# A change to a kernel

A Trainium2 kernel in raw Bass. Each change is traced through the code before it is run; then its result is given, and at the end why.

## The inputs

From the reference program:

~~~python
kernel_name = 'mk_sandwich_d1_jaxref_r8_5be1b3'
~~~

The reference program's inputs, by name, type and shape:

~~~text
L0_attn_hidden_states: float32 [2, 2048, 256]
L0_attn_ln_w: float32 [256]
L0_attn_ln_b: float32 [256]
L0_attn_W_in: float32 [256, 1288]
L0_attn_dt_bias: float32 [8]
L0_attn_A_log: float32 [8]
L0_attn_D: float32 [8]
L0_attn_norm_w: float32 [512]
L0_attn_W_out: float32 [512, 256]
L0_attn_fc1_w: float32 [256, 1024]
L0_attn_fc1_b: float32 [1024]
L0_attn_fc2_w: float32 [1024, 256]
L0_attn_fc2_b: float32 [256]
L0_ffn_gate_w: float32 [8, 256]
L0_ffn_w1: float32 [8, 176, 256]
L0_ffn_w2: float32 [8, 176, 256]
L0_ffn_w3: float32 [8, 256, 176]
L0_ffn_sw1: float32 [352, 256]
L0_ffn_sw2: float32 [352, 256]
L0_ffn_sw3: float32 [256, 352]
~~~

## The kernel

This version passes the check below. Parts that the changes do not touch are left out, as marked.

~~~python
from contextlib import ExitStack
import numpy as np
# ... lines 3 to 8 stand in the diff
ALU = mybir.AluOpType
ACT = mybir.ActivationFunctionType
AX_X = mybir.AxisListType.X
P = 128
DM = 256
KD = DM // P
NH, HD, NG, JH = 8, 64, 2, 4
DI = NH * HD
XB = NG * HD
INTER = 1024
KF = INTER // P
CH = 4
TB = CH * P
NE, EI = 8, 176
NX = NE + 2
EK = EI // 2
EPS = 1e-5
XBD = 2 * XB + NH
# ... lines 27 to 32 stand in the diff
    def __init__(self, eng, sem, per):
        self.eng, self.sem, self.per, self.base, self.n = eng, sem, per, 0, 0
    def start(self, base):
        self.base, self.n = base, 0
    def link(self, ins, carry=None):
        self.n += 1
        ins.then_inc(self.sem, 1)
        self.eng.wait_ge(self.sem, self.base + self.n)
        if carry is not None:
            self.eng.sem_inc(carry, 1)
    def mark(self, ins):
        self.n += 1
        ins.then_inc(self.sem, 1)
    def wait(self, carry=None):
        self.eng.wait_ge(self.sem, self.base + self.n)
        if carry is not None:
            self.eng.sem_inc(carry, 1)
    def end(self):
# ... lines 51 to 57 stand in the diff
    W12N = w12.shape[1]
    HT = NT // 2
    SJ = slot_tiles(x.shape[0])
# ... lines 61 to 63 left out
    with ExitStack() as ctx:
        def sb(name, shape, dt=F32):
            return ctx.enter_context(nc.sbuf_tensor(name, shape, dt))
        def bank(name):
            return ctx.enter_context(nc.psum_tensor(name, [P, 512], F32))
# ... lines 69 to 81 stand in the diff
        ident_b = sb("ident_b", [P, P], BF16)
        ident4 = sb("ident4", [P, CH, P])
        nhalf = sb("nhalf", [P, CH])
# ... lines 85 to 89 left out
        st1 = sb("st1", [P, CH, 6])
        mvb = sb("mvb", [P, CH, 2])
        mv1 = sb("mv1", [P, NT + CH, 2])
        rs1 = sb("rs1", [P, NT + CH])
# ... lines 94 to 99 stand in the diff
        sz = sb("sz", [P, CH, DI])
        mid = sb("mid", [P, 2 * KF * TB])
# ... lines 102 to 108 left out
        L = mid[:, KF * TB:].rearrange("p (h t) -> p h t", h=NH)
        xdt = sb("xdt", [P, 2, DI])
# ... lines 111 to 116 stand in the diff
        t3 = sb("t3", [P, DI])
        yg = sb("yg", [P, DI])
# ... lines 119 to 121 left out
        ub = sb("ub", [P, DM])
        o = sb("o", [P, DM])
# ... lines 124 to 133 stand in the diff
        xsT = Mf[:, DM:3 * DM].rearrange("p (a k t) -> p a k t", a=2, k=KD)
        heT = Mf[0:EK, 3 * DM:5 * DM].rearrange("p (a k t) -> p a k t", a=2, k=2)
# ... lines 136 to 142 stand in the diff
        acc = behind[:, 8 * DM:12 * DM].rearrange("p (u b d) -> p u b d", u=2, b=2)
        fT = [hsT, cT]
        RT = [sz[:].rearrange("p c d -> p (c d)")[:, q * NT * NE:(q + 1) * NT * NE] for q in range(8)]
# ... lines 146 to 161 stand in the diff
        OB = [W[0], O]
        YO = [O, Y]
        s_x, s_cs, s_rw, s_sel, s_win = sem("s_x"), sem("s_cs"), sem("s_rw"), sem("s_sel"), sem("s_win")
# ... lines 165 to 173 stand in the diff
        z_done, pt_done, cum_done, fc1_done = sem("z_done"), sem("pt_done"), sem("cum_done"), sem("fc1_done")
        bc_done, g_done, inter_done, inc_done = sem("bc_done"), sem("g_done"), sem("inter_done"), sem("inc_done")
        y_done, yt_done, o_done = sem("y_done"), sem("yt_done"), sem("o_done")
        st_ready, rs_ready, v_ready, hst_ready = sem("st_ready"), sem("rs_ready"), sem("v_ready"), sem("hst_ready")
# ... lines 178 to 181 left out
        gelu_ready, scan_done, m_ready = sem("gelu_ready"), sem("scan_done"), sem("m_ready")
# ... lines 183 to 187 left out
        zf_ready, s_zero, vf_ready, lg_done, lg_ready = sem("zf_ready"), sem("s_zero"), sem("vf_ready"), sem("lg_done"), sem("lg_ready")
# ... lines 189 to 195 stand in the diff
        phase = []
        for ph in "bde":
            phase.append({n: sem(f"{n}_{ph}") for n in (
                "xt_done", "xt_ready", "h12_done", "silu_ready", "he_ready", "het_done", "het_ready",
                "y_done", "y_used") + {"b": ("xf_ready",), "d": (), "e": ("xf_ready", "step")}[ph]})
        s_load = [sem(f"s_load{k}") for k in range(4)]
# ... lines 202 to 207 left out
        GATE = 2 * EI
# ... lines 209 to 215 left out
        def _(sp):
            sp.dma_start(cs[:], cst).then_inc(s_cs, 16)
            sp.dma_start(xa[:, 0:CH, :], x_d[:, 0:CH, :]).then_inc(s_x, 16)
            sp.wait_ge(s_x, 16)
            with sp.Fori(1, NB) as i:
                sp.dma_start(xa[:, bass.ts(i, CH), :], x_d[:, bass.ts(i, CH), :]).then_inc(s_x, 16)
                sp.wait_ge(s_x, i * 16 + 16)
                sp.sem_inc(carry, 1)
            sp.dma_start(xa[:, NT:NT + CH, :], x_d[:, 0:CH, :]).then_inc(s_x, 16)
            sp.wait_ge(zf_ready, 1)
            zr = SLOTS // P
# ... lines 227 to 232 stand in the diff
                sp.dma_start(xl[:, q, :], xs_dram[q * P:(q + 1) * P, :]).then_inc(s_load[q], 16)
            with sp.Fori(0, SJ // 4) as j:
                for q in range(4):
                    sp.wait_ge(D["xt_done"], j * 4 + q + 1)
                    sp.dma_start(xl[:, q, :], xs_d[:, bass.ds(j * 4 + q + 4, 1), :].rearrange("p s d -> p (s d)")).then_inc(s_load[q], 16)
                for q in range(4):
                    sp.wait_ge(D["y_used"], j * 4 + q + 3)
                    sp.dma_start(eo_d[:, bass.ds(j * 4 + q, 1), :].rearrange("p s d -> p (s d)"), ob[:, q, :]).then_inc(s_store[q], 16)
# ... lines 241 to 248 left out
        def _(pe):
            def x_to_v(k, bk):
                for c in range(CH):
                    mm = pe.transpose(bk[:, c * P:(c + 1) * P], v[:, c, k * P:(k + 1) * P], ident)
                mm.then_inc(vt_done, 1)
# ... lines 254 to 261 left out
            def yT(i, c):
                pe.wait_ge(ygn_ready, i * 4 + c + 1)
                bk = X[0] if c < 3 else W[2]
                for k in range(DI // P):
                    mm = pe.transpose(bk[:, k * P:(k + 1) * P], ygn[:, k * P:(k + 1) * P], ident)
                mm.then_inc(yt_done, 1)
            def out_proj(i, c):
                pe.wait_ge(ynt_ready, i * 4 + c + 1)
                for k in range(DI // P):
                    mm = pe.matmul(OB[c % 2][:, 0:DM], ynT[:, k, :], wout_s[:, k, :], start=False, stop=(k == DI // P - 1))
                mm.then_inc(o_done, 1)
# ... lines 273 to 290 stand in the diff
            xbd_of(0, 1)
            ct_of(0, 0)
            with pe.Fori(0, NB) as i:
# ... lines 294 to 299 stand in the diff
                    ct_of(i, j)
# ... lines 301 to 304 left out
                for c in range(CH):
# ... lines 306 to 316 stand in the diff
                            mm = pe.transpose(ptb[0:3 * NH, q * P:(q + 1) * P], parts[:, q, :, :].rearrange("p a h -> p (a h)"), ident_b[:])
# ... lines 318 to 323 left out
                pe.wait_ge(s_fc1, 16)
                for f in range(KF):
                    if f < 3:
# ... lines 327 to 336 stand in the diff
                        pe.wait_ge(pwd_ready, i * 3 + 3)
                    if f >= 2:
                        pe.wait_ge(scan_done, i * 8 + f - 1)
                    pe.matmul(X[(f + 1) % 2][:, :], sel_b[:, f, :], partsT[:, :, :].rearrange("p c t -> p (c t)"),
# ... lines 341 to 348 stand in the diff
                        pe.wait_ge(s_reset, i + 1)
# ... lines 350 to 359 left out
                    for g in range(NG):
                        mm = pe.matmul(X[1][g * HD:(g + 1) * HD, 0:JH * HD],
# ... lines 362 to 368 stand in the diff
                        pe.wait_ge(t2_done, i * 4 + c)
                    for h, at in ((0, 0), (1, 1), (2, 2), (3, 3), (7, 6), (6, 5), (5, 4), (4, None)):
# ... lines 371 to 374 left out
                    if c == CH - 1:
# ... lines 376 to 388 stand in the diff
                        mm = pe.matmul(OB[c % 2][:, 0:DM], gT[:, k, c * P:(c + 1) * P], fc2_s[:, k, :],
                                       start=(k == 0), stop=False)
                pe.wait_ge(hst_ready, i * 2 + 4)
# ... lines 392 to 397 left out
            def turn_block(n):
                pe.wait_ge(vf_ready, n * 4 + 4)
                for k in range(KD):
                    for c in range(CH):
                        mm = pe.transpose(X[1 - k][:, c * P:(c + 1) * P], v[:, c, k * P:(k + 1) * P], ident)
                    mm.then_inc(ft_done, 1)
            def router(n, u):
                pe.wait_ge(ft_ready, n * 2 + 2)
# ... lines 406 to 415 stand in the diff
                    turn_block(i * 2 + u + 1)
                    router(i * 2 + u, u)
            pe.wait_ge(ft_ready, (NB - 2) * 2 + 2)
# ... lines 419 to 464 left out
            def ranks():
                pe.wait_ge(mm_ready, 1)
                pe.matmul(Y[:, 0:NT * NE], cs[:, C_INCL:C_INCL + P], RT[7], start=True, stop=True).then_inc(rk_done, 1)
                pe.matmul(W[2][:, 0:NT * NE], cs[:, C_ONES:C_ONES + P], RT[7], start=True, stop=True).then_inc(rk_done, 1)
            def banks_free(S_, tiles, firsts):
                pe.wait_ge(S_["he_ready"], firsts)
                pe.wait_ge(S_["het_ready"], firsts - 1)
# ... lines 472 to 477 stand in the diff
            def expert_of(n):
                return pe.value_load(eid[0:1, bass.ds(n, 1)], min_val=0, max_val=NE - 1)
# ... lines 480 to 482 left out
            pe.wait_ge(s_load[0], 16)
            for q in range(3):
                pe.wait_ge(s_load[q], 16)
# ... lines 486 to 490 left out
                if q == 2:
# ... lines 492 to 506 stand in the diff
                    for k in range(2):
# ... lines 508 to 515 left out
            pe.wait_ge(D["xt_ready"], SJ + 3)
# ... lines 517 to 523 stand in the diff
                    dve.bn_stats(st1[:, c, :], xa[:, n * CH + c, :]).then_inc(dve_st, 1)
                dve.wait_ge(dve_st, n * 4 + 4)
                dve.sem_inc(carry, 1)
                for c in range(CH):
# ... lines 528 to 533 stand in the diff
                for c in range(CH):
                    dve.tensor_scalar(v[:, c, :], xa[:, n * CH + c, :], mv1[:, n * CH + c, 0:1], nw[:, 5, c:c + 1],
# ... lines 536 to 542 stand in the diff
                dve.tensor_copy(ident4[:, c, :], ident).then_inc(dve_init, 1)
            dve.memset(S[:], 0.0).then_inc(dve_init, 1)
            dve.memset(partsT[:, :, 0:1], 0.0).then_inc(dve_init, 1)
            dve.wait_ge(aneg_ready, 1)
            dve.tensor_scalar(a_neg[:], a_neg[:], -1.0, None, ALU.mult).then_inc(dve_init, 1)
# ... lines 548 to 556 stand in the diff
                dve.tensor_copy(xbd[:, c, :], X[c % 2][:, 0:XBD]).then_inc(xb_ready, 1)
# ... lines 558 to 565 stand in the diff
                for c in range(2, CH):
# ... lines 567 to 596 left out
                dve.wait_ge(pt_done, i + 1)
# ... lines 598 to 608 stand in the diff
                def mask(c, g):
# ... lines 610 to 615 stand in the diff
                                      W[(2 * c + g) % 2 + 1][:, :].rearrange("p (h t) -> p h t", h=JH),
                                      L[:, g * JH:(g + 1) * JH, c * P:(c + 1) * P], ALU.mult).then_inc(m_ready, 1)
                def finish_a(c):
# ... lines 619 to 623 left out
                    dve.tensor_tensor(o[:], OB[c % 2][:, 0:DM], ub[:], ALU.add).then_inc(o_used, 1)
                    dve.wait_ge(o_used, i * 4 + c + 1)
                    ch.link(dve.bn_stats(st3[:], o[:]), carry)
                    dve.bn_aggr(mv3[:], st3[:]).then_inc(st3_ready, 1)
                def finish_b(c):
                    t = i * CH + c
# ... lines 630 to 635 stand in the diff
                    dve.wait_ge(inter_done, i * 4 + c + 1)
# ... lines 637 to 646 left out
                    for g in range(NG):
                        q = slice(g * HD, (g + 1) * HD)
                        dve.tensor_tensor(S[q, :, g * HD:(g + 1) * HD], S[q, :, g * HD:(g + 1) * HD],
                                          X[1][q, 0:JH * HD].rearrange("p (j d) -> p j d", j=JH),
                                          ALU.add).then_inc(s_ready, 1)
# ... lines 652 to 655 left out
                    dve.tensor_tensor(t2[:], t1[:], Y[:, :], ALU.add).then_inc(t2_done, 1)
                    if c > 0:
                        finish_a(c - 1)
# ... lines 659 to 708 stand in the diff
            x_to_xf(B, HT, 1, 0)
            dve.wait_ge(lg_done, NB)
            dve.tensor_copy(RT[0], W[0][:, 0:NT * NE]).then_inc(lg_ready, 1)
# ... lines 712 to 755 left out
            link(dve.tensor_tensor(te(POSA), te(Y[:, 0:NT * NE]), OFF.rearrange("p (e t) -> p t e", e=NE), ALU.add))
# ... lines 757 to 763 stand in the diff
                                          iota[:, 0:SJ].unsqueeze(2).broadcast_to([P, SJ, NE]), ALU.is_le))
# ... lines 765 to 767 left out
                dve.tensor_copy(eid[:], eidf[:]).then_inc(eid_ready, 1)
            def gate(S_, a, n):
                dve.wait_ge(S_["silu_ready"], n)
                dve.tensor_tensor(he[:, a, :], hs_[:, a, :], W[a][:, EI:2 * EI], ALU.mult).then_inc(S_["he_ready"], 1)
# ... lines 772 to 810 left out
            def mix(m, u):
# ... lines 812 to 815 left out
                c5.mark(dve.scalar_tensor_tensor(a[0], gath[:, u, 0, 0, :], w[0][0], ysh[:, bass.ds(j, 1), :].rearrange("p s d -> p (s d)"),
                                                 ALU.mult, ALU.add))
# ... lines 818 to 823 stand in the diff
                dve.scalar_tensor_tensor(a[1], gath[:, u, 1, 1, :], w[1][1], a[1], ALU.mult, ALU.add).then_inc(gath_used, 1)
# ... lines 825 to 827 left out
                c5.wait(carry)
                for b in range(2):
                    dve.bn_aggr(mv5[:, u, b, :], st4[:, b, :]).then_inc(st5_ready, 1)
# ... lines 831 to 860 left out
            finish_out(HT // 2 - 1, 0)
# ... lines 862 to 874 stand in the diff
            def take_hs(n, k):
                act.wait_ge(vt_done, n * 2 + k + 1)
                act.activation(hsT[:, k, :], X[1 - k][:, :], ACT.Identity, bias=lnb[:, k:k + 1],
# ... lines 878 to 883 stand in the diff
# ... lines 884 to 888 left out
                act.activation(bT[:], X[0][:, :], ACT.Copy).then_inc(bt_ready, 1)
# ... lines 890 to 902 left out
                def take_y(c):
                    act.wait_ge(yt_done, i * 4 + c + 1)
                    bk = X[0] if c < 3 else W[2]
# ... lines 906 to 908 left out
                for c in range(CH):
# ... lines 910 to 916 left out
# ... lines 917 to 922 stand in the diff
                    if begun:
                        act.wait_ge(lg_done, n - 1)
                    for k in range(KD):
                        act.wait_ge(ft_done, n * 2 + k + 1)
                        act.activation(fT[u][:, k, :], X[1 - k][:, :], ACT.Copy).then_inc(ft_ready, 1)
# ... lines 928 to 942 left out
            def normed(j, s):
                t = j + HT
                act.activation(xf[:, 0, s, :], xa[:, bass.ds(t, 1), :].rearrange("p s d -> p (s d)"), ACT.Identity,
                               bias=nmf[:, bass.ds(t, 1)], scale=rsf[:, bass.ds(t, 1)]).then_inc(E["xf_ready"], 1)
# ... lines 947 to 978 left out
        def _(pool):
# ... lines 980 to 985 left out
            def norm_scales(n, link):
                pool.wait_ge(st_ready, n * 4 + 4)
                pool.sem_inc(carry, 1)
# ... lines 989 to 992 left out
                pool.tensor_copy(rs1[:, bass.ts(n, CH)], nw[:, 2, :]).then_inc(rs1_ready, 1)
# ... lines 994 to 1006 stand in the diff
                    return ap.rearrange("p (g j) -> p g j", g=NG).unsqueeze(3).broadcast_to([P, NG, JH, HD])
                def steps(c):
# ... lines 1009 to 1012 left out
                    pool.tensor_tensor(heads(xw[:, c % 2, :]), heads(xdt[:, c % 2, :]), bc(pwd[:, 1, c, :]),
# ... lines 1014 to 1022 stand in the diff
                    rsqrt(pc.link, r3[:, 1:2], r3[:, 0:1], mv3[:, 1:2]).then_inc(r3_ready, 1)
                for c in range(CH):
# ... lines 1025 to 1028 left out
                    pool.tensor_tensor(heads(dx[:]), xh, bc(rw[:, R_D:R_D + NH]), ALU.mult).then_inc(dx_ready, 1)
# ... lines 1030 to 1041 left out
                    pool.sem_inc(carry, 1)
                    pc.link(pool.tensor_scalar(rr[:, 1:2], rr[:, 0:1], 1.0 / DI, EPS, ALU.mult, ALU.add))
# ... lines 1044 to 1061 stand in the diff
                return bass.IndirectOffsetOnAxis(ap=posb[:, s, k, b:b + 1].bitcast(U32), axis=0)
            def scatter_four(r, begun):
                for q in range(4):
                    j = r * 4 + q
                    if begun:
                        pool.wait_ge(s_scat[0][q], r * 32)
                        pool.wait_ge(s_scat[1][q], r * 32)
                        pool.sem_inc(carry, 1)
                    places(j, q, j + 1)
                    for b in range(2):
                        pool.wait_ge(xg_ready if b else B["xf_ready"], j + 1)
# ... lines 1073 to 1079 stand in the diff
                scatter_four(r, True)
            for landed in s_scat[0] + s_scat[1]:
                pool.wait_ge(landed, 32 * HT // 4)
            for q in range(4):
                pool.wait_ge(s_store[q], 16 * (SJ // 4))
# ... lines 1085 to 1087 left out
            def last_scales(j, u):
# ... lines 1089 to 1092 left out
                pool.tensor_tensor(r5[:, u, 1, :], r5[:, u, 0, :], nhalf[:, 0:2], ALU.pow).then_inc(r5_ready, 1)
# ... lines 1094 to 1097 left out
            with pool.Fori(0, HT // 2 - 1) as m:
# ... lines 1099 to 1106 stand in the diff
                    gather(u, 1)
            last_scales(HT - 2, 0)
            last_scales(HT - 1, 1)
def kernel(**inputs):
# ... lines 1111 to 1116 left out
    w_in = g("W_in")
# ... lines 1118 to 1120 left out
    w_in = np.concatenate([w_in[:, :o1], w_in[:, o1 + cc:], c_cols], 1)
# ... lines 1122 to 1126 left out
    w12 = np.ascontiguousarray(np.concatenate(gates, 0).T)
    w3 = np.concatenate([f("sw3").T, f("w3").transpose(0, 2, 1).reshape(NE * EI, DM)], 0)
    cols = np.concatenate([g("ln_w").reshape(KD, P).T, g("ln_b").reshape(KD, P).T,
# ... lines 1130 to 1150 left out
~~~

## The check

Each version is built for the chip and then run in the instruction-level simulator with its race detector on. The run must end, and the outputs must be finite and agree with the reference within bounds. A version can fail by a data race, a semaphore race, a deadlock, NaN or inf, wrong values, a read of memory that it has not written, or a refusal by the build. The simulator fills memory that was never written with NaN and refuses most reads of bytes that still belong to an earlier tile.

## Change 1, to the kernel above

~~~diff
--- before.py
+++ after.py
@@ -3,6 +3,7 @@
 import concourse.bass as bass
 from concourse import mybir
 F32 = mybir.dt.float32
+F32R = mybir.dt.float32r
 BF16 = mybir.dt.bfloat16
 I32 = mybir.dt.int32
 U32 = mybir.dt.uint32
@@ -27,6 +28,8 @@
 A_MIN = -200.0
 C_ID, C_INCL, C_AFTER, C_ONES, C_IOTA, C_FIRST, C_COLS, C_KEEP = 0, 128, 256, 384, 512, 640, 648, 664
 NC_C = 672
+HIGH = -(1 << 12)
+WEIGHT_SPLITS = 3
 R_DTB, R_ALOG, R_D, R_FB = 0, 8, 16, 24
 NC_R = 24 + DM
 class Chain:
@@ -51,7 +54,7 @@
         assert self.n == self.per, self.n
 def slot_tiles(tokens):
     most = (2 * tokens + NE * (P - 1)) // P
-    return -(-most // 4) * 4
+    return -(-most // 8) * 8
 def build(nc, x, w_in, w_out, fc1, fc2, w12, w3, cst, rows, sel, out):
     NT = x.shape[0] // P
     NB = NT // CH
@@ -69,13 +72,33 @@
         def sem(name):
             return ctx.enter_context(nc.semaphore(name))
         xa = sb("xa", [P, NT + CH, DM])
-        win_s = sb("win_s", [P, KD, 2 * DI + XBD])
+        win_s = sb("win_s", [P, KD, XBD + P])
         late = sb("late", [P, 2 * NX * DM])
-        fc1_s = late[:, 0:KD * INTER].rearrange("p (k n) -> p k n", k=KD)
-        fc2_s = late[:, KD * INTER:KD * INTER + KF * DM].rearrange("p (k n) -> p k n", k=KF)
-        wout_s = late[:, KD * INTER + KF * DM:].rearrange("p (k n) -> p k n", k=DI // P)
+        fc2_s = late[:, 0:KF * DM].rearrange("p (k n) -> p k n", k=KF)
+        wout_s = late[:, KF * DM:KF * DM + DI // P * DM].rearrange("p (k n) -> p k n", k=DI // P)
         w3_s = late[0:EK, :].rearrange("p (k n) -> p k n", k=2 * NX)
+        SPLIT = [TB, DI, DI - P, INTER]
+        with nc.sbuf_tensor("split_s", [P, 2 * KD * sum(SPLIT)], F32R) as split_s:
+            at = [2 * KD * sum(SPLIT[:q]) for q in range(len(SPLIT) + 1)]
+            hr, z_r, c_r, fc1_r = (split_s[:, at[q]:at[q + 1]].rearrange("p (a k n) -> p a k n", a=2, k=KD)
+                                   for q in range(len(SPLIT)))
         w12_s = sb("w12_s", [P, KD, W12N])
+        xf = sb("xf", [P, 2, 4, DM])
+        rsm = sb("rsm", [P, 4, NT])
+        cw = sb("cw", [P, 2, NT])
+        posf = sb("posf", [P, 2, NT])
+        pos = sb("pos", [P, 2, NT + 2], I32)
+        tl = sb("tl", [P, 5, NE])
+        eidf = sb("eidf", [P, SJ + 4])
+        eid = sb("eid", [P, SJ + 4], I32)
+        posb = sb("posb", [P, 4, 2, 2], I32)
+        nmf = sb("nmf", [P, NT + CH])
+        st4 = sb("st4", [P, 2, 6])
+        mv5 = sb("mv5", [P, 2, 2, 2])
+        r5 = sb("r5", [P, 2, 2, 2])
+        taken = KD * W12N + 8 * DM + 10 * NT + 4 + 5 * NE + 2 * (SJ + 4) + 16 + NT + CH + 12 + 16
+        split_rest = sb("split_rest", [P, at[-1] - taken])
+        gate_s = sb("gate_s", [P, KD, NE])
         cs = sb("cs", [P, NC_C])
         rw = sb("rw", [P, NC_R])
         sel_b = sb("sel_b", [3 * NH, NH, P], BF16)
@@ -94,6 +117,7 @@
         nw = sb("nw", [P, 6, CH])
         v = sb("v", [P, CH, DM])
         hsT = sb("hsT", [P, KD, TB])
+        high = sb("high", [P, 1], I32)
         xbd = sb("xbd", [P, CH, XBD])
         cT = sb("cT", [P, JH, TB])
         bT = sb("bT", [P, TB])
@@ -111,6 +135,14 @@
         xw = sb("xw", [P, 2, DI])
         dx = sb("dx", [P, DI])
         M = sb("M", [P, 2, NH, P])
+        raw = mid[:, KF * TB:KF * TB + KD * sum(SPLIT[1:])]
+        made = mid[:, NH * P:NH * P + KD * (SPLIT[1] + SPLIT[2])]
+        two = lambda ap: ap.rearrange("p (k n) -> p k n", k=KD)
+        z_w, c_w, fc1_w = (two(raw[:, o:o + KD * n]) for o, n in (
+            (0, DI), (KD * DI, DI - P), (KD * (2 * DI - P), INTER)))
+        weight_splits = [(z_w, two(made[:, 0:KD * DI]), z_r), (c_w, two(made[:, KD * DI:]), c_r),
+                         (fc1_w, two(M[:].rearrange("p a h t -> p (a h t)")), fc1_r)]
+        hs_made = M[:, 0].rearrange("p h t -> p (h t)").rearrange("p (k n) -> p k n", k=KD)
         S = sb("S", [P, JH, P])
         t1 = sb("t1", [P, DI])
         t2 = sb("t2", [P, DI])
@@ -124,10 +156,12 @@
         st3 = sb("st3", [P, 6])
         mv3 = sb("mv3", [P, 2])
         r3 = sb("r3", [P, 2])
-        mvf = sb("mvf", [P, NT + CH, 2])
-        rsf = sb("rsf", [P, NT + CH])
-        nmf = sb("nmf", [P, NT + CH])
-        posb = sb("posb", [P, 4, 2, 2], I32)
+        stf = sb("stf", [P, CH, 6])
+        mvg = sb("mvg", [P, CH, 2])
+        nf = sb("nf", [P, 2, CH])
+        mvf_all = sb("mvf_all", [P, CH + NT + CH, 2])
+        rsf_all = sb("rsf_all", [P, CH + NT + CH])
+        mvf, rsf = mvf_all[:, CH:, :], rsf_all[:, CH:]
         zero = sb("zero", [P, 1, DM])
         Mf = M[:].rearrange("p a h t -> p (a h t)")
         xfT = Mf[:, 0:DM].rearrange("p (k t) -> p k t", k=KD)
@@ -136,7 +170,6 @@
         hs_ = Mf[:, 5 * DM:5 * DM + 2 * EI].rearrange("p (a n) -> p a n", a=2)
         he = Mf[:, 5 * DM + 2 * EI:5 * DM + 4 * EI].rearrange("p (a n) -> p a n", a=2)
         ysh = mid[:, 0:HT * DM].rearrange("p (t d) -> p t d", t=HT)
-        xf = win_s[:].rearrange("p k n -> p (k n)")[:, 0:8 * DM].rearrange("p (b s d) -> p b s d", b=2, s=4)
         behind = mid[:, KF * TB:]
         xl = behind[:, 0:4 * DM].rearrange("p (s d) -> p s d", s=4)
         ob = behind[:, 4 * DM:8 * DM].rearrange("p (s d) -> p s d", s=4)
@@ -146,16 +179,6 @@
         RC = [cT[:].rearrange("p c d -> p (c d)")[:, q * NT * NE:(q + 1) * NT * NE] for q in range(5)]
         gath = cT[:].rearrange("p c d -> p (c d)")[:, 0:8 * DM].rearrange("p (u b k d) -> p u b k d", u=2, b=2, k=2)
         grid = cT[:].rearrange("p c d -> p (c d)")[:, 5 * NT * NE:5 * NT * NE + SJ * NE]
-        rsm = sb("rsm", [P, 4, NT])
-        cw = sb("cw", [P, 2, NT])
-        posf = sb("posf", [P, 2, NT])
-        pos = sb("pos", [P, 2, NT], I32)
-        tl = sb("tl", [P, 5, NE])
-        eidf = sb("eidf", [P, SJ + 4])
-        eid = sb("eid", [P, SJ + 4], I32)
-        st4 = sb("st4", [P, 2, 6])
-        mv5 = sb("mv5", [P, 2, 2, 2])
-        r5 = sb("r5", [P, 2, 2, 2])
         W = [bank(f"W{k}") for k in range(3)]
         X = [bank(f"X{k}") for k in range(2)]
         Y, I, O = bank("Y"), bank("I"), bank("O")
@@ -165,9 +188,9 @@
         s_fc1, s_fc2, s_wout, s_w12, s_w3 = sem("s_fc1"), sem("s_fc2"), sem("s_wout"), sem("s_w12"), sem("s_w3")
         s_out = sem("s_out")
         dve_step, pool_step = sem("dve_step"), sem("pool_step")
-        dve_step2, pool_step2 = sem("dve_step2"), sem("pool_step2")
         consts_ready, aneg_ready, dve_init, pool_init = sem("consts_ready"), sem("aneg_ready"), sem("dve_init"), sem("pool_init")
         mv_ready = sem("mv_ready")
+        made_ready, lo_ready, hi_ready = sem("made_ready"), sem("lo_ready"), sem("hi_ready")
         carry = sem("carry")
         dve_st, pool_norm, rs1_ready, dx_ready = sem("dve_st"), sem("pool_norm"), sem("rs1_ready"), sem("dx_ready")
         vt_done, xb_done, ct_done, bt_done = sem("vt_done"), sem("xb_done"), sem("ct_done"), sem("bt_done")
@@ -189,7 +212,7 @@
         ft_done, ft_ready, mx_ready, ex_ready, mm_ready = sem("ft_done"), sem("ft_ready"), sem("mx_ready"), sem("ex_ready"), sem("mm_ready")
         stf_ready, rsf_ready, mvf_ready, rk_done, pos_ready, eid_ready = (
             sem("stf_ready"), sem("rsf_ready"), sem("mvf_ready"), sem("rk_done"), sem("pos_ready"), sem("eid_ready"))
-        dve_route, dve_eid, dve_st2, rsn_ready = sem("dve_route"), sem("dve_eid"), sem("dve_st2"), sem("rsn_ready")
+        dve_route, dve_eid = sem("dve_route"), sem("dve_eid")
         posb_ready, ve5_ready, xg_ready = sem("posb_ready"), sem("ve5_ready"), sem("xg_ready")
         nmf_ready = sem("nmf_ready")
         s_scat = [[sem(f"s_scat{b}{q}") for q in range(4)] for b in range(2)]
@@ -227,6 +250,9 @@
             sp.dma_start(xs_dram.rearrange("(p r) d -> p r d", p=P), zero[:].broadcast_to([P, zr, DM])).then_inc(s_zero, 16)
             sp.wait_ge(o_done, NB * CH)
             sp.dma_start(w3_s, w3.rearrange("(k p) n -> p k n", p=EK)).then_inc(s_w3, 16)
+            sp.wait_ge(lo_ready, NB + WEIGHT_SPLITS + 1)
+            sp.wait_ge(hi_ready, NB + WEIGHT_SPLITS + 1)
+            sp.dma_start(w12_s[:], w12.rearrange("(k p) n -> p k n", p=P)).then_inc(s_w12, 16)
             for landed in s_scat[0] + s_scat[1]:
                 sp.wait_ge(landed, 32 * HT // 4)
             for q in range(4):
@@ -273,18 +299,29 @@
             def xbd_of(n, c):
                 for k in range(KD):
                     mm = pe.matmul(X[c % 2][:, 0:XBD], hsT[:, k, c * P:(c + 1) * P],
-                                   win_s[:, k, DI:DI + XBD], start=(k == 0), stop=(k == KD - 1))
+                                   win_s[:, k, 0:XBD], start=(k == 0), stop=(k == KD - 1))
                 mm.then_inc(xb_done, 1)
+            def three(bk, pairs):
+                for k, (a, a_lo, b, b_lo) in enumerate(pairs):
+                    pe.matmul(bk[:, :], a, b, start=(k == 0), stop=False)
+                    pe.matmul(bk[:, :], a_lo, b, start=False, stop=False)
+                    mm = pe.matmul(bk[:, :], a, b_lo, start=False, stop=(k == KD - 1))
+                return mm
+            def by_weights(w, n):
+                return [(w[:, 0, k, n], w[:, 1, k, n], hr[:, 0, k, :], hr[:, 1, k, :]) for k in range(KD)]
             def ct_of(n, j):
+                if j > 0:
+                    three(W[j % 3], by_weights(c_r, slice((j - 1) * P, j * P))).then_inc(ct_done, 1)
+                    return
                 for k in range(KD):
-                    mm = pe.matmul(W[j % 3][:, :], win_s[:, k, DI + XBD + j * P:DI + XBD + (j + 1) * P],
+                    mm = pe.matmul(W[j % 3][:, :], win_s[:, k, XBD:XBD + P],
                                    hsT[:, k, :], start=(k == 0), stop=(k == KD - 1))
                 mm.then_inc(ct_done, 1)
             pe.wait_ge(s_cs, 16)
             pe.wait_ge(v_ready, CH)
             x_to_v(0, X[1])
             x_to_v(1, X[0])
-            pe.wait_ge(s_win, 16)
+            pe.wait_ge(s_win, 48)
             pe.wait_ge(consts_ready, 1)
             pe.wait_ge(hst_ready, 2)
             xbd_of(0, 0)
@@ -294,6 +331,8 @@
                 for c in range(2, CH):
                     pe.wait_ge(xb_ready, i * 4 + c - 1)
                     xbd_of(i, c)
+                pe.wait_ge(lo_ready, i + WEIGHT_SPLITS + 1)
+                pe.wait_ge(hi_ready, i + WEIGHT_SPLITS + 1)
                 for j in range(1, JH):
                     if j == 3:
                         pe.wait_ge(ct_ready, i * 4 + 1)
@@ -306,11 +345,10 @@
                     pe.wait_ge(ct_ready, i * 4 + min(c + 2, 4))
                     if c == 3:
                         pe.wait_ge(sz_ready, i * 4 + 1)
-                    for k in range(KD):
-                        mm = pe.matmul(W[(c + 1) % 3][:, :], hsT[:, k, c * P:(c + 1) * P], win_s[:, k, 0:DI],
-                                       start=(k == 0), stop=(k == KD - 1))
-                    mm.then_inc(z_done, 1)
-                    if c == 1:
+                    t = slice(c * P, (c + 1) * P)
+                    three(W[(c + 1) % 3], [(hr[:, 0, k, t], hr[:, 1, k, t], z_r[:, 0, k, :], z_r[:, 1, k, :])
+                                           for k in range(KD)]).then_inc(z_done, 1)
+                    if c == 2:
                         pe.wait_ge(parts_ready, i + 1)
                         ptb = X[1][:, :].bitcast(BF16)
                         for q in range(CH):
@@ -327,10 +365,7 @@
                         pe.wait_ge(sz_ready, i * 4 + f + 2)
                     else:
                         pe.wait_ge(gelu_ready, i * 8 + f - 2)
-                    for k in range(KD):
-                        mm = pe.matmul(W[(f + 2) % 3][:, :], fc1_s[:, k, f * P:(f + 1) * P], hsT[:, k, :],
-                                       start=(k == 0), stop=(k == KD - 1))
-                    mm.then_inc(fc1_done, 1)
+                    three(W[(f + 2) % 3], by_weights(fc1_r, slice(f * P, (f + 1) * P))).then_inc(fc1_done, 1)
                     if f == 0:
                         pe.wait_ge(pt_ready, i + 1)
                     if f == 1:
@@ -341,8 +376,9 @@
                               start=True, stop=True).then_inc(bc_done, 1)
                 pe.wait_ge(s_fc2, 16)
                 pe.wait_ge(s_wout, 16)
-                pe.wait_ge(gelu_ready, i * 8 + 8)
+                pe.wait_ge(gelu_ready, i * 8 + 6)
                 scores(i, 0, 0)
+                pe.wait_ge(gelu_ready, i * 8 + 7)
                 scores(i, 0, 1)
                 for c in range(CH):
                     if c == 0:
@@ -362,7 +398,7 @@
                                        xbd[:, c, XB + g * HD:XB + (g + 1) * HD],
                                        xw[:, c % 2, g * JH * HD:(g + 1) * JH * HD], start=True, stop=True)
                     mm.then_inc(inc_done, 1)
-                    if c > 0:
+                    if c == CH - 1:
                         yT(i, c - 1)
                     pe.wait_ge(m_ready, i * 8 + 2 * c + 2)
                     if c > 0:
@@ -376,13 +412,17 @@
                         pe.wait_ge(v_ready, i * 4 + 8)
                         pe.wait_ge(s_ready, i * 8 + 8)
                         x_to_v(0, X[1])
-                    if c > 0:
                         out_proj(i, c - 1)
-                    if c < CH - 1:
+                        x_to_v(1, X[0])
+                    else:
+                        if c > 0:
+                            yT(i, c - 1)
                         scores(i, c + 1, 0)
                         scores(i, c + 1, 1)
-                    else:
-                        x_to_v(1, X[0])
+                        if c > 0:
+                            out_proj(i, c - 1)
+                    if c == 0:
+                        pe.wait_ge(gelu_ready, i * 8 + 8)
                     if c >= 2:
                         pe.wait_ge(o_used, i * 4 + c - 1)
                     for k in range(KF):
@@ -406,10 +446,10 @@
                 for c in range(CH):
                     for k in range(KD):
                         mm = pe.matmul(W[0][:, bass.ds((n * CH + c) * NE, NE)], fT[u][:, k, c * P:(c + 1) * P],
-                                       w12_s[:, k, GATE:GATE + NE], start=(k == 0), stop=(k == KD - 1))
+                                       gate_s[:, k, :], start=(k == 0), stop=(k == KD - 1))
                 mm.then_inc(lg_done, 1)
             turn_block(0)
-            pe.wait_ge(s_w12, 16)
+            pe.wait_ge(s_sel, 32)
             with pe.Fori(0, NB // 2 - 1) as i:
                 for u in range(2):
                     pe.wait_ge(ft_ready, (i * 2 + u) * 2 + 2)
@@ -472,6 +512,7 @@
                 pe.wait_ge(S_["y_used"], tiles + 2)
             pe.wait_ge(lg_ready, 1)
             pe.wait_ge(s_w3, 16)
+            pe.wait_ge(s_w12, 16)
             shared(B, ranks)
             banks_free(B, HT, 2 * HT + 2)
             pe.wait_ge(B["xt_ready"], HT + 2)
@@ -492,15 +533,16 @@
                     pe.wait_ge(D["he_ready"], 1)
                 eid_first(e, q)
             turn(D, 1, 0)
-            with pe.Fori(0, SJ // 4) as j:
-                for q in range(4):
-                    n = j * 4 + q
-                    e = expert_of(n)
-                    pe.wait_ge(s_load[(q + 3) % 4], j * 16 + (32 if q + 3 >= 4 else 16))
+            with pe.Fori(0, SJ // 8) as j:
+                es = {}
+                for q in range(8):
+                    n = j * 8 + q
+                    e = es[q] if q in es else expert_of(n)
+                    e3 = es[q + 3] = expert_of(n + 3)
+                    pe.wait_ge(s_load[(q + 3) % 4], j * 32 + 16 * ((q + 3) // 4 + 1))
                     for k in range(KD):
                         mm = pe.transpose(I[:, k * P:(k + 1) * P], xl[:, (q + 3) % 4, k * P:(k + 1) * P], ident)
                     mm.then_inc(D["xt_done"], 1)
-                    e3 = expert_of(n + 3)
                     pe.wait_ge(D["het_ready"], n + 1)
                     turn(D, n + 2, (q + 1) % 2)
                     pe.wait_ge(D["y_used"], n + 1)
@@ -517,7 +559,7 @@
             shared(E)
         @block.vector
         def _(dve):
-            ch = Chain(dve, dve_step, 33)
+            ch = Chain(dve, dve_step, 37)
             def norm(i, n):
                 dve.wait_ge(s_x, n * 16 + 16)
                 for c in range(CH):
@@ -528,6 +570,11 @@
                     dve.bn_aggr(mvb[:, c, :], st1[:, c, :]).then_inc(st_ready, 1)
                 dve.wait_ge(st_ready, n * 4 + 4)
                 dve.tensor_copy(mv1[:, bass.ts(n, CH), :], mvb[:]).then_inc(mv_ready, 1)
+            def second_stats(n):
+                for c in range(CH):
+                    dve.bn_aggr(mvg[:, c, :], stf[:, c, :]).then_inc(stf_ready, 1)
+                dve.wait_ge(stf_ready, n * 4 + 4)
+                dve.tensor_copy(mvf_all[:, bass.ds(n * CH, CH), :], mvg[:]).then_inc(mvf_ready, 1)
             def norm_out(n):
                 dve.wait_ge(mv_ready, n + 1)
                 dve.wait_ge(rs_ready, n + 1)
@@ -536,7 +583,7 @@
                                       ALU.subtract, ALU.mult).then_inc(v_ready, 1)
             norm(0, 0)
             dve.wait_ge(s_cs, 16)
-            dve.wait_ge(s_sel, 16)
+            dve.wait_ge(s_sel, 32)
             dve.tensor_copy(sel_b[:, :, :].rearrange("p h m -> p (h m)"), sel_f).then_inc(dve_init, 1)
             dve.tensor_copy(ident_b[:], ident).then_inc(dve_init, 1)
             for c in range(CH):
@@ -548,9 +595,11 @@
             dve.tensor_scalar(keep[:], cs[:, C_KEEP:C_KEEP + NB], -1.0, None, ALU.mult).then_inc(dve_init, 1)
             dve.memset(mvf[:, NT:, :], 0.0).then_inc(dve_init, 1)
             dve.memset(rsf[:, NT:], 0.0).then_inc(dve_init, 1)
+            dve.memset(high[:], HIGH).then_inc(dve_init, 1)
+            dve.memset(stf[:], 0.0).then_inc(dve_init, 1)
             dve.memset(zero[:], 0.0).then_inc(zf_ready, 1)
-            dve.wait_ge(dve_init, 12)
-            dve.memset(rsm[:, 0, 0:1], 0.0).then_inc(consts_ready, 1)
+            dve.wait_ge(dve_init, 14)
+            dve.memset(st3[:, 0:1], 0.0).then_inc(consts_ready, 1)
             norm_out(0)
             def take_xbd(n, c):
                 dve.wait_ge(xb_done, n * 4 + c + 1)
@@ -558,8 +607,20 @@
             def take_ct(n, j):
                 dve.wait_ge(ct_done, n * 4 + j + 1)
                 dve.tensor_copy(cT[:, j, :], W[j % 3][:, :]).then_inc(ct_ready, 1)
+            def split(src, made, parts_, n):
+                cols = src.shape[2]
+                dve.tensor_tensor(made.bitcast(I32), src.bitcast(I32), high[:].unsqueeze(2).broadcast_to([P, KD, cols]),
+                                  ALU.bitwise_and).then_inc(made_ready, 1)
+                dve.wait_ge(made_ready, n + 1)
+                dve.tensor_tensor(parts_[:, 1], src, made, ALU.subtract).then_inc(lo_ready, 1)
+            for n in range(WEIGHT_SPLITS):
+                dve.wait_ge(*((s_fc1, 16) if n == 2 else (s_win, 48)))
+                split(*weight_splits[n], n)
             take_xbd(0, 0)
             take_xbd(0, 1)
+            dve.wait_ge(hst_ready, 2)
+            dve.wait_ge(hi_ready, WEIGHT_SPLITS)
+            split(hsT[:], hs_made, hr, WEIGHT_SPLITS)
             take_ct(0, 0)
             with dve.Fori(0, NB) as i:
                 ch.start(i * ch.per)
@@ -598,11 +659,11 @@
                 ptv = X[1][:, :].bitcast(BF16)[0:3 * NH, 0:TB].rearrange("p (c t) -> p c t", c=CH)
                 dve.tensor_copy(partsT[:, :, 1:P], ptv[:, :, 1:P]).then_inc(pt_ready, 1)
                 norm(i, i + 1)
+                second_stats(i)
                 for h in range(NH):
                     dve.wait_ge(bc_done, i * 8 + h + 1)
                     dve.tensor_tensor_scan(L[:, h, :], X[(h + 1) % 2][:, :], ident4[:, :, :].rearrange("p c t -> p (c t)"),
                                            0.0, ALU.mult, ALU.add).then_inc(scan_done, 1)
-                norm_out(i + 1)
                 dve.tensor_tensor(S[:].bitcast(I32).rearrange("p j m -> p (j m)"), S[:].bitcast(I32).rearrange("p j m -> p (j m)"),
                                   keep[:, bass.ds(i, 1)].broadcast_to([P, JH * P]),
                                   ALU.bitwise_and).then_inc(s_reset, 1)
@@ -610,6 +671,7 @@
                     dve.wait_ge(g_done, i * 8 + 2 * c + g + 1)
                     if c == 0 and g == 0:
                         dve.wait_ge(scan_done, i * 8 + 8)
+                        dve.wait_ge(hi_ready, i + WEIGHT_SPLITS + 1)
                     if c >= 2:
                         dve.wait_ge(y_done, i * 4 + c - 1)
                     dve.tensor_tensor(M[:, c % 2, g * JH:(g + 1) * JH, :],
@@ -630,6 +692,7 @@
                     dve.wait_ge(r3_ready, i * 4 + c + 1)
                     ch.link(dve.tensor_scalar(ub[:], o[:], mv3[:, 0:1], r3[:, 1:2], ALU.subtract, ALU.mult))
                     ch.link(dve.tensor_tensor(xa[:, t, :], xa[:, t, :], ub[:], ALU.add))
+                    ch.link(dve.bn_stats(stf[:, c, :], xa[:, t, :]))
                 mask(0, 0)
                 mask(0, 1)
                 for c in range(CH):
@@ -659,50 +722,35 @@
                     if c < CH - 1:
                         mask(c + 1, 0)
                         mask(c + 1, 1)
-                    if c > 0:
+                    if c == 0:
+                        norm_out(i + 1)
+                    else:
                         finish_b(c - 1)
                 take_xbd(i + 1, 0)
                 take_xbd(i + 1, 1)
+                dve.wait_ge(hst_ready, i * 2 + 4)
+                split(hsT[:], hs_made, hr, i + WEIGHT_SPLITS + 1)
                 take_ct(i + 1, 0)
                 finish_a(CH - 1)
                 finish_b(CH - 1)
                 ch.end()
             for S_ in phase:
                 dve.sem_inc(S_["y_used"], 2)
-            cf = Chain(dve, dve_step2, CH)
-            def tile_stats(n):
-                for c in range(CH):
-                    dve.bn_stats(st1[:, c, :], xa[:, n * CH + c, :]).then_inc(dve_st2, 1)
-            def block_stats(n):
-                cf.start(n * cf.per)
-                dve.wait_ge(dve_st2, n * 4 + 4)
-                dve.sem_inc(carry, 1)
-                for c in range(CH):
-                    cf.link(dve.bn_aggr(mvb[:, c, :], st1[:, c, :]), carry)
-                dve.tensor_copy(mvf[:, bass.ds(n * CH, CH), :], mvb[:]).then_inc(mvf_ready, 1)
-                dve.wait_ge(mvf_ready, n + 1)
-                dve.sem_inc(stf_ready, 1)
+            second_stats(NB)
             def normed(n):
-                dve.wait_ge(rsf_ready, n + 1)
+                dve.wait_ge(rsf_ready, n + 2)
                 for c in range(CH):
                     t = n * CH + c
                     dve.tensor_scalar(v[:, c, :], xa[:, t, :], mvf[:, t, 0:1], rsf[:, bass.ds(t, 1)],
                                       ALU.subtract, ALU.mult).then_inc(vf_ready, 1)
-            tile_stats(0)
-            block_stats(0)
-            tile_stats(1)
             normed(0)
-            block_stats(1)
-            with dve.Fori(1, NB - 1) as i:
-                tile_stats(i + 1)
+            with dve.Fori(1, NB) as i:
                 dve.wait_ge(ft_done, i * 2)
                 normed(i)
-                block_stats(i + 1)
-            dve.wait_ge(ft_done, NB * 2 - 2)
-            normed(NB - 1)
             def x_to_xf(S_, t, b, s):
                 dve.tensor_scalar(xf[:, b, s, :], xa[:, t, :], mvf[:, t, 0:1], rsf[:, bass.ds(t, 1)],
                                   ALU.subtract, ALU.mult).then_inc(xg_ready if b else S_["xf_ready"], 1)
+            dve.wait_ge(mvf_ready, NB + 1)
             dve.scalar_tensor_tensor(nmf[:], mvf[:, :, 0], -1.0, rsf[:], ALU.mult, ALU.mult).then_inc(nmf_ready, 1)
             x_to_xf(B, 0, 0, 0)
             x_to_xf(B, 1, 0, 1)
@@ -757,7 +805,8 @@
             for k, mark in enumerate((OH0, OH1)):
                 link(dve.tensor_tensor(KY, mark, POSA, ALU.mult))
                 link(dve.tensor_reduce(posf[:, k, :], te(KY), AX_X, ALU.add))
-            dve.tensor_copy(pos[:], posf[:]).then_inc(pos_ready, 1)
+            dve.tensor_copy(pos[:, :, 0:NT], posf[:]).then_inc(pos_ready, 1)
+            dve.memset(pos[:, :, NT:], 0).then_inc(pos_ready, 1)
             def tile_experts():
                 gj = grid.rearrange("p (j e) -> p j e", e=NE)
                 ce.link(dve.tensor_tensor(gj, ends.unsqueeze(1).broadcast_to([P, SJ, NE]),
@@ -818,6 +867,9 @@
                 dve.wait_ge(s_gath[u][1], m * 32 + 32)
                 dve.wait_ge(E["y_done"], j + 1)
                 dve.scalar_tensor_tensor(a[1], gath[:, u, 1, 0, :], w[1][0], YO[u][:, 0:DM], ALU.mult, ALU.add).then_inc(E["y_used"], 1)
+                for b in range(2):
+                    dve.tensor_copy(posb[:, u, :, b], pos[:, :, bass.ds(j + 2 + b * HT, 1)].rearrange("p k o -> p (k o)")
+                                    ).then_inc(posb_ready, 1)
                 c5.wait()
                 dve.scalar_tensor_tensor(a[0], gath[:, u, 0, 1, :], w[0][1], a[0], ALU.mult, ALU.add).then_inc(gath_used, 1)
                 dve.wait_ge(E["y_used"], j + 3)
@@ -862,13 +914,16 @@
             finish_out(HT // 2 - 1, 1)
         @block.scalar
         def _(act):
-            act.dma_start(win_s[:], w_in.rearrange("(k p) n -> p k n", p=P)).then_inc(s_win, 16)
+            win_d = w_in.rearrange("(k p) n -> p k n", p=P)
+            act.dma_start(z_w, win_d[:, :, 0:DI]).then_inc(s_win, 16)
+            act.dma_start(win_s[:], win_d[:, :, DI:DI + XBD + P]).then_inc(s_win, 16)
+            act.dma_start(c_w, win_d[:, :, DI + XBD + P:]).then_inc(s_win, 16)
             act.dma_start(rw[:], rows.broadcast_to([P, NC_R])).then_inc(s_rw, 16)
             act.dma_start(sel_f, sel).then_inc(s_sel, 16)
-            act.dma_start(fc1_s, fc1.rearrange("(k p) n -> p k n", p=P)).then_inc(s_fc1, 16)
+            act.dma_start(gate_s[:], w12.rearrange("(k p) n -> p k n", p=P)[:, :, GATE:GATE + NE]).then_inc(s_sel, 16)
+            act.dma_start(fc1_w, fc1.rearrange("(k p) n -> p k n", p=P)).then_inc(s_fc1, 16)
             act.dma_start(fc2_s, fc2.rearrange("(k p) n -> p k n", p=P)).then_inc(s_fc2, 16)
             act.dma_start(wout_s, w_out.rearrange("(k p) n -> p k n", p=P)).then_inc(s_wout, 16)
-            act.dma_start(w12_s[:], w12.rearrange("(k p) n -> p k n", p=P)).then_inc(s_w12, 16)
             act.wait_ge(s_rw, 16)
             act.activation(a_neg[:], rw[:, R_ALOG:R_ALOG + NH], ACT.Exp).then_inc(aneg_ready, 1)
             act.wait_ge(s_cs, 16)
@@ -878,6 +933,13 @@
                                scale=lnw[:, k:k + 1]).then_inc(hst_ready, 1)
             take_hs(0, 0)
             take_hs(0, 1)
+            def take_high(made, dst, n):
+                act.wait_ge(lo_ready, n + 1)
+                act.activation(dst, made, ACT.Copy).then_inc(hi_ready, 1)
+            for n in range(WEIGHT_SPLITS):
+                _, made, parts_r = weight_splits[n]
+                take_high(made, parts_r[:, 0], n)
+            take_high(hs_made, hr[:, 0], WEIGHT_SPLITS)
             with act.Fori(0, NB) as i:
                 act.wait_ge(na_ready, i + 1)
                 act.activation(dtw[:, 2, :, :], dtw[:, 1, :, :], ACT.Exp).then_inc(e_ready, 1)
@@ -917,6 +979,7 @@
                     act.wait_ge(rr_ready, i * 4 + c + 1)
                     act.activation(ygn[:], yg[:], ACT.Copy, scale=rr[:, 3:4]).then_inc(ygn_ready, 1)
                 take_y(CH - 1)
+                take_high(hs_made, hr[:, 0], i + WEIGHT_SPLITS + 1)
             def two_blocks(i, begun):
                 for u in range(2):
                     n = i * 2 + u
@@ -994,13 +1057,19 @@
                 link(rsqrt(link, nw[:, 4, :], nw[:, 1, :], nw[:, 3, :], CH))
                 pool.wait_ge(rs1_ready, n + 1)
                 pool.tensor_tensor(nw[:, 5, :], nw[:, 4, :], nw[:, 2, :], ALU.mult).then_inc(rs_ready, 1)
+            def second_scales(n, link):
+                pool.wait_ge(stf_ready, n * 4 + 4)
+                pool.sem_inc(carry, 1)
+                link(pool.tensor_scalar(nf[:, 0, :], mvg[:, :, 1], EPS, 1.0, ALU.add, ALU.mult))
+                link(pool.tensor_tensor(nf[:, 1, :], nf[:, 0, :], nhalf[:], ALU.pow), carry)
+                pool.tensor_copy(rsf_all[:, bass.ds(n * CH, CH)], nf[:, 1, :]).then_inc(rsf_ready, 1)
             PN = 7
-            pn = Chain(pool, pool_norm, PN)
+            pn = Chain(pool, pool_norm, PN + 2)
             norm_scales(0, pn.link)
             pool.wait_ge(s_rw, 16)
             with pool.Fori(0, NB) as i:
                 pc.start(i * pc.per)
-                pn.start(i * PN + PN)
+                pn.start(i * pn.per + PN)
                 def heads(ap):
                     return ap.rearrange("p (g j d) -> p g j d", g=NG, j=JH)
                 def bc(ap):
@@ -1014,9 +1083,10 @@
                                        ALU.mult).then_inc(xw_ready, 1)
                 pool.wait_ge(dt_ready, i + 1)
                 norm_scales(i + 1, pn.link)
-                pn.end()
                 steps(0)
                 steps(1)
+                second_scales(i, pn.link)
+                pn.end()
                 def finish(c):
                     pool.wait_ge(st3_ready, i * 4 + c + 1)
                     pool.sem_inc(carry, 1)
@@ -1044,18 +1114,10 @@
                     pool.tensor_tensor(rr[:, 3:4], rr[:, 1:2], nhalf[:, 0:1], ALU.pow).then_inc(rr_ready, 1)
                 finish(CH - 1)
                 pc.end()
-            cf = Chain(pool, pool_step2, 1)
-            with pool.Fori(0, NB) as i:
-                cf.start(i * cf.per)
-                pool.wait_ge(stf_ready, i + 1)
-                pool.sem_inc(carry, 1)
-                cf.link(pool.tensor_scalar(nw[:, 0, :], mvb[:, :, 1], EPS, 1.0, ALU.add, ALU.mult))
-                pool.tensor_tensor(nw[:, 1, :], nw[:, 0, :], nhalf[:], ALU.pow).then_inc(rsn_ready, 1)
-                pool.wait_ge(rsn_ready, i + 1)
-                pool.sem_inc(carry, 1)
-                pool.tensor_copy(rsf[:, bass.ts(i, CH)], nw[:, 1, :]).then_inc(rsf_ready, 1)
+            pn.start(NB * pn.per + PN)
+            second_scales(NB, pn.link)
             def places(j, s, n):
-                pool.tensor_copy(posb[:, s], pos[:].rearrange("p k (b t) -> p k b t", b=2)[:, :, :, bass.ds(j, 1)].rearrange("p k b o -> p k (b o)")
+                pool.tensor_copy(posb[:, s], pos[:, :, 0:NT].rearrange("p k (b t) -> p k b t", b=2)[:, :, :, bass.ds(j, 1)].rearrange("p k b o -> p k (b o)")
                                  ).then_inc(posb_ready, 1)
                 pool.wait_ge(posb_ready, n)
             def place(s, b, k):
@@ -1073,7 +1135,7 @@
                         pool.sem_inc(carry, 1)
                         for k in range(2):
                             pool.indirect_dma_start(xs_dram, place(q, b, k), xf[:, b, q, :], None).then_inc(s_scat[b][q], 16)
-            pool.wait_ge(pos_ready, 1)
+            pool.wait_ge(pos_ready, 2)
             pool.wait_ge(s_zero, 16)
             scatter_four(0, False)
             with pool.Fori(1, HT // 4) as r:
@@ -1099,8 +1161,7 @@
                 for u in range(2):
                     j = m * 2 + u
                     pool.wait_ge(gath_used, j * 2 + 2)
-                    pool.sem_inc(carry, 1)
-                    places(j + 2, u, j + HT + 3)
+                    pool.wait_ge(posb_ready, HT + 2 + j * 2 + 2)
                     pool.sem_inc(carry, 1)
                     gather(u, 0)
                     last_scales(j, u)
~~~

### Trace

1. Hunks in order.
 - F32R, `HIGH`, `WEIGHT_SPLITS = 3`; `slot_tiles` rounds to 8.
 - `win_s` shrinks. `fc1_s` leaves `late`. `split_s` is opened and closed, and `w12_s`, `xf`, routing tensors and `split_rest` follow it. `gate_s` is new.
 - `raw`, `made` and `hs_made` are views of `mid` and `M`. `stf`, `mvg`, `nf`, `mvf_all` and `rsf_all` are new. `pos` gains two columns.
 - Semaphores `made_ready`, `lo_ready`, `hi_ready` are added; the step2 chains, `dve_st2` and `rsn_ready` go.
 - SP loads `w12_s` late.
 - PE: three-product matmuls, pt transposes at c == 2, gelu waits 6/7/8, `yT`/`out_proj`/`scores` reordered, `gate_s` in the router, expert loop unrolled by 8.
 - DVE: `split`, `second_stats`, moved `norm_out`, `bn_stats(stf)`, `posb` copies in `mix`.
 - ACT: new DMAs and `take_high`. Pool: `second_scales`, and a changed `posb_ready` wait.

2. Overlay size. `SPLIT` sums to 512+512+384+1024 = 2432, so `split_s` has 9728 words. `w12_s` takes 2·(10·352+8) = 7056 if the weights hold only gates and router; `xf` takes 2048. `taken` counts 10·NT+4 for `rsm`, `cw`, `posf`, `pos`, then `tl`, `eidf`, `eid`, 16 for `posb`, NT+4, 12 and 16. Each agrees with its shape. With NT = 32 and SJ = 72 the sum is 9700, below 9728, so `split_rest` is positive.

3. Could a new tenant write over live `split_s` bytes? `w12_s` covers `hr`, `z_r`, `c_r` and the start of `fc1_r`. Its DMA waits `o_done` NB·CH, `lo_ready` NB+4 and `hi_ready` NB+4. The last splits have index NB+3, so both halves are written, and the last out projection follows every three-product matmul. `xf` lies in `fc1_r`; its first DVE write follows `finish_a(CH - 1)`, which needs the final output matmul. The old constant memset of `rsm` would have hit live bytes, but it is now `st3[:, 0:1]`.

4. Staging. `raw` is 2·1920 = 3840 words in the 4096-word L half. `made` runs from word 1024 to 2816 in the other half. fc1's made part is all of M, 2·8·128 = 2048. `split` waits `made_ready` n+1 before subtracting, and ACT waits `lo_ready` n+1 before copying. The first `hs_made` write waits `hi_ready` 3, so fc1's made values were read. L is later overwritten by scans on the DVE that read `raw`. Gelu's outputs into `mid` follow `take_high` on ACT.

5. Can `hs_made`, which is M[:, 0], meet a mask or a PE read? Block i+1 is split after all four `t2` steps, and the last needs Y of c = 3, after PE's read of M[:, 0] at c = 2. `mask(0, 0)` waits `hi_ready` i+4, exactly the count after block i's copy, index i+3. PE also waits lo and hi at i+4. The old `hr` was consumed by fc1 before those outputs. No overlap remains.

6. Legality. Both operands of each new matmul are F32R views; each output is 512 fp32, one bank. Three products per k start only at k = 0 and stop at k = 1. The AND takes int32 bitcasts, and the Trainium skill says such bit operations are exact on the 32-bit lane. -4096 is exact in fp32, so the memset gives the mask.

7. PSUM reorder. f = 5, 6, 7 use W[1], W[2], W[0]. Scores (0,0) and (0,1) use W[1] and W[2], and wait gelu 6 and 7; fc2 for c = 0 uses W[0] and waits 8. At c = 3, `x_to_v(1, X[0])` follows `out_proj(i, 2)`, whose `ynt_ready` i·4+3 wait proves X[0] was drained. At c = 1, DVE's `finish_a(0)` needs `out_proj(0)`, issued after scores for c = 2. Those scores need masks of c = 1, made at DVE step 0, so no cycle appears.

8. Second norm counts. `second_stats(i)` fills `mvf_all` slot i with block i-1; `second_stats(NB)` fills block NB-1. Four added links make 33+4 = 37. The Pool chain: 7 before the loop, then base i·9+7 with 7+2 links, ending at NB·9+7. `normed(n)` waits `rsf_ready` n+2, right for slot n+1. `mvg` is rewritten only after `r3_ready` waits, which follow Pool's linked read of it. `dve_init` now counts 14 and the wait says 14.

9. At i = 0 `bn_aggr` runs on the zeroed `stf`. Could a zero count give NaN? The result lands in slot 0 of `mvf_all` and `rsf_all`; `mvf` and `rsf` start at CH, so no later value uses it. The Trainium skill does not say how zero counts aggregate. If that gave NaN and the check examined every result, it would be a fault, and this stays a risk.

10. Expert loop. n = 8j+q; tile n+3 uses load slot (q+3)%4 and count 2j+(q+3)//4+1, matching the wait. For q = 7 it is 16·(2j+3), right for load ten-based n+3. SJ is a multiple of 8, and the highest `eid` index is SJ+2, inside SJ+4.

11. `posb_ready` now has two producers. Pool's `places` raises it to HT+2 before the loop, as the removed argument `j + HT + 3` shows. DVE adds two per tile, and Pool waits HT+4 at j = 0 and HT+6 at j = 1; those are ordered on one engine. Could DVE's first pair meet Pool's wait for HT+2? `mix` for tile 0 waits only for gathers of u = 0. If the startup issues those gathers before `places` for u = 1, the pair could. The lines between `last_scales` and the loop are left out, so the order is undecided.

12. `posb` bytes. DVE writes slot u after both gather waits of that slot, so index reads are over. It reads `pos` at up to HT+1 and NT+1, within NT+2; the extra two are set by the new memset, and Pool waits `pos_ready` 2.

13. Weighing. Counts, overlay and bank reuse close, the overlay if the weights hold only gates and router. The riskiest new access is the late `w12_s` load over `split_s`, closed by `sp.wait_ge(hi_ready, NB + WEIGHT_SPLITS + 1)` beside the `o_done` wait. Two doubts stay: the shared `posb_ready` at startup, and the zero aggregate. Neither is shown to fail, so a pass is forecast, with a semaphore race as the main alternative.

Verdict before the run: it passes the check (chance of passing: 60 in 100).

### Result

The version produced NaN or inf.

~~~text
NonfiniteError: mvg has 1024 nan elements, 100%
~~~

## Trying a fix

Step 9 found it: 1024 is P·CH·2, all of `mvg`, which fits the first `second_stats` reading an all-zero `stf`, counts included. The seed must have nonzero counts and finite variance; seeding 1.0 keeps every semaphore count and touches only the unused first slot.

~~~diff
--- before.py
+++ after.py
@@ -597,5 +597,5 @@
             dve.memset(rsf[:, NT:], 0.0).then_inc(dve_init, 1)
             dve.memset(high[:], HIGH).then_inc(dve_init, 1)
-            dve.memset(stf[:], 0.0).then_inc(dve_init, 1)
+            dve.memset(stf[:], 1.0).then_inc(dve_init, 1)
             dve.memset(zero[:], 0.0).then_inc(zf_ready, 1)
             dve.wait_ge(dve_init, 14)
~~~

With 1.0 in every field, the counts are positive and the mean and variance are finite and positive, so Pool's `pow` on `nf` is finite too. Slot 0 of `mvf_all` and `rsf_all` lies before the views `mvf` and `rsf`, so no used value changes. No count or space moves. The remaining risk is a second fault that the early NaN hid, above all the two producers of `posb_ready`; a pass is more likely than not. Chance of passing: 82 in 100.

The patched version failed with a semaphore race.

~~~text
SemaphoreRace: DVE (I-2940) increments semaphore 195:posb_ready from 18 to 19 and is not ordered after Pool (I-4229)'s wait for it >= 18, which can be met by Pool (I-4226) (incremented it to 18) and also by this update: on hardware the wait may pass after either.
~~~

### A second try, on top of the first

The NaN is gone; the fault it hid is the one step 11 left undecided. DVE's `mix` raises `posb_ready` from 18 to 19 while a Pool wait for at least 18 is pending. The last printed row load, t = 31, makes HT 16, so 18 is HT + 2: the wait inside Pool's second startup `places`. DVE's copies for tile 0 follow only the gathers of u = 0, likely issued before that `places`. Its first increment can therefore stand in for Pool's own, since it follows neither the wait nor the increment counted. The change set this off by giving `posb_ready` a second producer. The repair must keep the two producers apart. A semaphore for DVE's copies, counted from zero, does that without delaying `mix` behind Pool; Pool's loop then waits j * 2 + 2.

~~~diff
--- before.py
+++ after.py
@@ -216,4 +216,5 @@
         posb_ready, ve5_ready, xg_ready = sem("posb_ready"), sem("ve5_ready"), sem("xg_ready")
         nmf_ready = sem("nmf_ready")
+        posd_ready = sem("posd_ready")
         s_scat = [[sem(f"s_scat{b}{q}") for q in range(4)] for b in range(2)]
         phase = []
@@ -870,5 +871,5 @@
                 for b in range(2):
                     dve.tensor_copy(posb[:, u, :, b], pos[:, :, bass.ds(j + 2 + b * HT, 1)].rearrange("p k o -> p (k o)")
-                                    ).then_inc(posb_ready, 1)
+                                    ).then_inc(posd_ready, 1)
                 c5.wait()
                 dve.scalar_tensor_tensor(a[0], gath[:, u, 0, 1, :], w[0][1], a[0], ALU.mult, ALU.add).then_inc(gath_used, 1)
@@ -1162,5 +1163,5 @@
                     j = m * 2 + u
                     pool.wait_ge(gath_used, j * 2 + 2)
-                    pool.wait_ge(posb_ready, HT + 2 + j * 2 + 2)
+                    pool.wait_ge(posd_ready, j * 2 + 2)
                     pool.sem_inc(carry, 1)
                     gather(u, 0)
~~~

`posb_ready` is left to Pool alone and ends at HT + 2. The new semaphore is raised by DVE alone, two per tile, so Pool's wait for j * 2 + 2 counts exactly the copies through tile j; later increments follow those on the same engine. The change removed four semaphores and added three, so one more restores the old total. The risk is a further hidden fault in the last phase or wrong values at the end. Chance of passing: 83 in 100.

The patched version passed the check.

The runs confirm both faults: the seed ended the NaN, and the separate semaphore cures the race without ordering one producer behind the other. The patched version was not run on a chip. No printed row load has t = 31; HT = 16 comes from step 2's NT = 32 and `HT = NT // 2`. "Likely issued before" guessed at left-out lines. The message does not say that Pool's wait was pending, only that the increment is not ordered after it. Before the copies for tile 0, `mix` also waits for `E["y_done"]`, so they do not follow "only the gathers of u = 0". The seed also passes through `mvg` and `nf`. "Must keep the two producers apart" is too strong; ordering them would also serve.

## Why change 1 failed

For the NaN, the deciding rule is the check's own: NaN or inf is a failure, and it was applied to a buffer on the way. By the code slot 0 reaches no output; a chip was not run. Before the change, each aggregate followed real statistics.

For the race, an increment that a wait did not count, but that can stand in for one it counted, must be ordered after the wait or after the increments it counted. Before the change, Pool alone raised `posb_ready`, so its own program order supplied that.

The trace in hindsight. Step 9 met the right line and let it go. It showed correctly that slot 0 is never used, but left "if that gave NaN and the check examined every result" as a doubt. Step 13 then said "Neither is shown to fail" and forecast a pass. An aggregate over zeroed statistics happens on every schedule, and should have outranked a pass.

Step 11 named the second fault and stopped at "the order is undecided". The useful question was whether any printed wait orders DVE's first pair after Pool's wait for HT+2. None does: the printed waits before that pair are for a gather of u = 0 and for `E["y_done"]`. A startup that issued that gather after Pool's wait would have ordered the pair, but those lines are left out, so the trace should have counted the race as a likely failure. The second run reported this race.

In step 10, "load ten-based n+3" is garbled, though the count 16·(2j+3) is right. Step 3's remark that the old memset of `rsm` would have hit live bytes is wrong: that memset stands before the splits in the DVE's order, and those bytes of `fc1_r` are first written by the later split of fc1.

To carry over. When a change runs a statistics aggregate one trip before its inputs exist, work out what the placeholder makes it divide by; under a check that rejects NaN on the way, an unused result does not excuse it. When a semaphore gains a second producer, prove for every wait that each increment it does not count, but that can stand in for one it counts, comes after it or after those it counts.
